# A change to a kernel

A Trainium2 kernel in Tile. Each change is traced through the code before it is run; then its result is given, and at the end why.

## The kernel

This version passes the check below. Parts that the changes do not touch are left out, as marked.

~~~python
import math
from collections import deque
from contextlib import ExitStack
import concourse.bass as bass
import concourse.tile as tile
from concourse import mybir
from concourse._compat import with_exitstack
F32 = mybir.dt.float32
BF = mybir.dt.bfloat16
I32 = mybir.dt.int32
U16 = mybir.dt.uint16
U32 = mybir.dt.uint32
AF = mybir.ActivationFunctionType
# ... lines 14 to 19 stand in the diff
D = 256
HEADS = 4
HD = 32
NE = 8
# ... lines 24 to 34 stand in the diff
               w_out, b_out, rw, w1, b1, w2, b2, out):
    nc = tc.nc
    N = x.shape[0]
    E = src.shape[0]
    NB = (N + P - 1) // P
    tail = N - (NB - 1) * P
    EP = max(p for p in range(1, P + 1) if E % p == 0)
    EC = E // EP
    NCH = max(c for c in range(1, 6) if EC % c == 0)
    CW = EC // NCH
    NS = (E + NB * (P - 1)) // P
    groups = [(b, min(G, NB - b)) for b in range(0, NB, G)]
    falling = [(max(NB - r - G, 0), min(G, NB - r)) for r in range(0, NB, G)]
    NG = len(groups)
    NC = (NS + P - 1) // P
    FAR = 1 << 21
    def ends_by(r):
# ... lines 52 to 58 stand in the diff
    y_tab = [dram.tile([NB * P, D], F32, name=f"y{i}") for i in range(3)]
    z_tab = [dram.tile([NB * P, D], F32, name=f"z{i}") for i in range(3)]
    xT_tab = dram.tile([P, 2, NB * P], F32, name="xT_tab")
    xa_tab = dram.tile([NB * P, D], F32, name="xa_tab")
    def rows(t, b, n):
        return t[b * P:(b + n) * P, :].rearrange("(j p) d -> p j d", p=P)
    def load_x(t, b, n):
        if b + n < NB or tail == P:
            nc.sync.dma_start(t[:, :n, :], rows(x, b, n))
            return
        nc.vector.memset(t, 0.0)
        if n > 1:
            nc.sync.dma_start(t[:, :n - 1, :], rows(x, b, n - 1))
        nc.sync.dma_start(t[:tail, n - 1, :], x[N - tail:N, :])
    def spread(t):
        return bass.AP(tensor=t.tensor, offset=t.offset,
                       ap=[[0, P], [D, t.shape[0]], [1, D]])
    diff = consts.tile([P, P], I32, name="diff")
    nc.gpsimd.iota(diff, pattern=[[1, P]], base=0, channel_multiplier=-1)
    ident = consts.tile([P, P], F32, name="ident")
    nc.vector.tensor_scalar(ident, diff, 0.0, None, op0=OP.is_equal)
    cols = consts.tile([P, P], F32, name="cols")
    nc.gpsimd.iota(cols, pattern=[[1, P]], base=0, channel_multiplier=0,
# ... lines 82 to 90 stand in the diff
    bo_sb = consts.tile([P, 1, D], F32, name="bo_sb")
    m2_sb = consts.tile([P, 2, D], F32, name="m2_sb")
    wlr_sb = consts.tile([P, 3, 2, 2 * D], F32, name="wlr_sb")
    wq_sb = consts.tile([P, 2, HEADS * HD], F32, name="wq_sb")
    wk_sb = consts.tile([P, 2, HEADS * HD], F32, name="wk_sb")
    wv_sb = consts.tile([P, 2, HEADS * HD], F32, name="wv_sb")
    wo_sb = consts.tile([P, D], F32, name="wo_sb")
    slot_stack = ctx.enter_context(ExitStack())
    slotp = slot_stack.enter_context(tc.tile_pool(name="slotp", bufs=1, side="right"))
    where = slotp.tile([1, NS], I32, name="where")
    other = slotp.tile([1, 1], I32, name="other")
    src_of = slotp.tile([P, NC * P], I32, name="src_of")
    dst_of = slotp.tile([P, NC * P], F32, name="dst_of")
# ... lines 104 to 112 left out
    def normed(o, t, mv, rs, n):
        nc.vector.reciprocal(rs[:, :n], rs[:, :n])
        for j in range(n):
            nc.vector.tensor_scalar(o[:, j, :], t[:, j, :], mv[:, j, 0:1], rs[:, j:j + 1],
                                    op0=OP.subtract, op1=OP.mult)
    def linear(psum, bufs, pool, layer, w, hT, b, n):
        yz, late = None, None
        def evict(j, yz, p):
            nc.scalar.copy(yz[:, j % 2, :D], p[:, :D])
            nc.vector.tensor_add(yz[:, j % 2, D:], p[:, D:], bl_sb[:, layer, :])
            if j % 2 == 1 or j == n - 1:
                m = j % 2 + 1
                nc.sync.dma_start(rows(y_tab[layer], b + j + 1 - m, m), yz[:, :m, :D])
                nc.sync.dma_start(rows(z_tab[layer], b + j + 1 - m, m), yz[:, :m, D:])
        for j in range(n):
            if j % 2 == 0:
                yz = pool.tile([P, 2, 2 * D], F32, name="yz", tag="t_d")
            p = psum.tile([P, 2 * D], F32, name="p_mm", tag="p_mm", bufs=bufs)
# ... lines 131 to 133 left out
            if late:
                evict(*late)
            late = j, yz, p
# ... lines 137 to 139 left out
    with ExitStack() as first:
        sort = first.enter_context(tc.tile_pool(name="sort", bufs=1))
        work = first.enter_context(tc.tile_pool(name="work", bufs=2))
        psum = first.enter_context(tc.tile_pool(name="psum1", bufs=1, space=PSUM))
# ... lines 144 to 192 left out
        unsorted = nc.values_load(fall_i[0:1, 0:1], min_val=0, max_val=P,
                                  skip_runtime_bounds_check_because="a count of partitions")
        def place_all():
# ... lines 196 to 211 left out
            ends = sort.tile([EP, NB + 1], F32, name="ends_e")
# ... lines 213 to 224 left out
            for c in range(NCH):
# ... lines 226 to 235 left out
                at = work.tile([EP, CW], I32, name="at", tag="t2", bufs=1)
                nc.vector.tensor_copy(at, pos)
                for i in range(CW):
# ... lines 239 to 242 left out
                    tc.declare_no_dep(st.ins, group="edges",
                                      reason="each edge has a place of its own")
# ... lines 245 to 279 left out
        nc.vector.tensor_scalar(row0, row0, float(P), None, op0=OP.mult)
        row_i = sort.tile([NB + 1, 1], I32, name="row_i")
        nc.vector.tensor_copy(row_i, row0)
        near = sort.tile([NB + 1, P, 2], I32, name="near")
        nc.gpsimd.indirect_dma_start(
            out=near.rearrange("p c t -> p (c t)"), out_offset=None, in_=edges,
            in_offset=bass.IndirectOffsetOnAxis(ap=row_i[:, 0:1], axis=0))
        start_c = sort.tile([P, 1], F32, name="start_c")
        nc.vector.memset(start_c, 0.0)
        near_lt = sort.tile([NB + 1, P], F32, name="near_lt")
        nc.vector.tensor_scalar(near_lt, near[:, :, 1], first_of[:NB + 1], None,
                                op0=OP.is_lt, op1=OP.add, accum_out=start_c[:NB + 1])
        nc.vector.tensor_add(start_c[:NB + 1], start_c[:NB + 1], row0)
        turn_i = sort.tile([P, NB + 1], I32, name="turn_i")
        nc.gpsimd.iota(turn_i, pattern=[[1, NB + 1]], base=-NB, channel_multiplier=1)
        turn = sort.tile([P, NB + 1], F32, name="turn")
        nc.vector.tensor_scalar(turn, turn_i, 0.0, None, op0=OP.is_equal)
        p_st = psum.tile([P, NB + 1], F32, name="p_st", tag="p_sm")
        nc.tensor.matmul(p_st, start_c.to_broadcast([P, P]), turn, start=True, stop=True)
        starts = sort.tile([P, NB + 1], F32, name="starts")
        nc.vector.tensor_copy(starts, p_st)
        n_i = sort.tile([P, NB], I32, name="n_i")
        nc.vector.tensor_sub(n_i, starts[:, :NB], starts[:, 1:])
        nc.vector.tensor_scalar(n_i, n_i, float(P - 1), None, op0=OP.add)
        nc.vector.tensor_scalar(n_i, n_i, 7, None, op0=OP.logical_shift_right)
        slots = sort.tile([P, NB], F32, name="slots")
        nc.vector.tensor_copy(slots, n_i)
        ends = sort.tile([P, NB], F32, name="ends")
        nc.vector.tensor_tensor_scan(ends, ones[:, :NB], slots, 0.0, op0=OP.mult, op1=OP.add)
        shift = sort.tile([P, NB], F32, name="shift")
        nc.vector.tensor_sub(shift, slots, ends)
        nc.vector.scalar_tensor_tensor(shift, shift, float(P), starts[:, 1:],
                                       op0=OP.mult, op1=OP.add)
        step = sort.tile([P, NB], F32, name="step")
        nc.vector.memset(step[:, NB - 1:], float(FAR))
        nc.vector.tensor_sub(step[:, :NB - 1], shift[:, 1:], shift[:, :NB - 1])
        p_en = psum.tile([P, P], F32, name="p_en", tag="p_sm")
        nc.tensor.transpose(p_en[:NB, :], ends, ident)
        end_c = sort.tile([NB, 1], F32, name="end_c")
        nc.vector.tensor_copy(end_c, p_en[:NB, 0:1])
        for s0 in range(0, NS, 512):
            n = min(512, NS - s0)
            nums = work.tile([NB, 512], F32, name="nums", bufs=1)
            nc.gpsimd.iota(nums, pattern=[[1, 512]], base=s0, channel_multiplier=0,
                           allow_small_or_imprecise_dtypes=True)
            past = work.tile([NB, 512], F32, name="past", bufs=1)
            nc.vector.tensor_scalar(past, nums, end_c, None, op0=OP.is_ge)
            p_blk = psum.tile([1, 512], F32, name="p_blk", tag="p_sm")
# ... lines 328 to 343 stand in the diff
        slot_no = sort.tile([P, NC], F32, name="slot_no")
        nc.gpsimd.iota(slot_no, pattern=[[P, NC]], base=0, channel_multiplier=1,
                       allow_small_or_imprecise_dtypes=True)
        for c in range(NC):
            past = work.tile([P, NB], F32, name="past_c")
            nc.vector.tensor_scalar(past, ends, slot_no[:, c:c + 1], None, op0=OP.is_le)
            of = work.tile([P, 2], F32, name="of")
            nc.vector.reduce_sum(of[:, 0:1], past, axis=AX.X)
            nc.vector.tensor_mul(past, past, step)
            nc.vector.reduce_sum(of[:, 1:2], past, axis=AX.X)
            nc.vector.scalar_tensor_tensor(of[:, 1:2], slot_no[:, c:c + 1], float(P), of[:, 1:2],
                                           op0=OP.mult, op1=OP.add)
            nc.vector.tensor_scalar(of[:, 1:2], of[:, 1:2], shift[:, 0:1], float(E),
                                    op0=OP.add, op1=OP.min)
            of_i = work.tile([P, 1], I32, name="of_i")
            nc.vector.tensor_copy(of_i, of[:, 1:2])
            nc.vector.tensor_scalar(of[:, 0:1], of[:, 0:1], -float(P), float((NB - 1) * P),
                                    op0=OP.mult, op1=OP.add)
            got = work.tile([P, P, 2], I32, name="got")
            nc.gpsimd.indirect_dma_start(
                out=got.rearrange("p c t -> p (c t)"), out_offset=None, in_=edges,
                in_offset=bass.IndirectOffsetOnAxis(ap=of_i[:, 0:1], axis=0))
            got_f = work.tile([P, 2, P], F32, name="got_f")
            nc.vector.tensor_copy(got_f[:, 0, :], got[:, :, 0])
            nc.vector.tensor_scalar(got_f[:, 1, :], got[:, :, 1], of[:, 0:1], None,
                                    op0=OP.subtract)
            for t, to in ((0, src_of), (1, dst_of)):
                p_t = psum.tile([P, P], F32, name="p_t", tag="p_mm", bufs=5)
                nc.tensor.transpose(p_t, got_f[:, t, :], ident)
                nc.vector.tensor_copy(to[:, c * P:(c + 1) * P], p_t)
        for b, n in falling[EARLY:]:
            first_norm(b, n)
    def slot(layer, s, at, to_of, msgs, work, psum):
        w = W if layer == 0 else D
        msg = msgs[s % len(msgs)]
        nc.gpsimd.indirect_dma_start(
            out=msg[:, :D], out_offset=None, in_=y_tab[layer],
            in_offset=bass.IndirectOffsetOnAxis(ap=src_of[:, s:s + 1], axis=0))
        hot = work.tile([P, P], F32, name="hot", bufs=6)
        nc.vector.tensor_scalar(hot, cols, dst_of[:, s:s + 1], None, op0=OP.is_equal)
        p = psum.tile([P, W], F32, name="p_agg", bufs=2)
# ... lines 385 to 394 stand in the diff
        if layer == 0:
            nc.vector.tensor_scalar(inv[:, r0:r0 + n], sums[:, :n, D], 1.0, None, op0=OP.max)
            nc.vector.reciprocal(inv[:, r0:r0 + n], inv[:, r0:r0 + n])
            m = work.tile([P, G, D], F32, name="mean", tag="t_a")
        for j in range(n):
            i = n - 1 - j
            if layer == 0:
                nc.vector.tensor_scalar(m[:, j, :], sums[:, i, :D], inv[:, r0 + i:r0 + i + 1], None,
                                        op0=OP.mult)
            else:
                nc.vector.scalar_tensor_tensor(h[:, j, :], sums[:, i, :D],
                                               inv[:, r0 + i:r0 + i + 1], h[:, j, :],
                                               op0=OP.mult, op1=OP.add)
        nc.vector.memset(sums if layer == 0 else sums[:, :n, :D], 0.0)
        if layer == 0:
            return m
        if layer == 2:
            nc.sync.dma_start(rows(z_tab[2], b, n), h[:, :n, :])
        else:
            nc.vector.scalar_tensor_tensor(h[:, :n, :], h[:, :n, :], SLOPE, h[:, :n, :],
                                           op0=OP.mult, op1=OP.max)
        return h
    def turned(t, n, work, psum, tag):
        tT = work.tile([P, 2, G * P], F32, name="turned", tag=tag)
        ps = []
        for k in range(2):
            p_tr = psum.tile([P, G * P], F32, name="p_tr", tag=("p_tr", "p_sm")[k], bufs=1)
            for j in range(n):
                nc.tensor.transpose(p_tr[:, j * P:(j + 1) * P], t[:, j, k * P:(k + 1) * P], ident)
# ... lines 424 to 437 stand in the diff
                                         wlr_sb[:, 0, k, :D], start=(k == 0), stop=(k == 1))
                yield 0.9 * nj
                hs = h[:, j0:j0 + nj, :]
                nc.vector.tensor_add(hs, hs, p[:, :nj, :])
                nc.vector.scalar_tensor_tensor(hs, hs, SLOPE, hs, op0=OP.mult, op1=OP.max)
        hT = yield from turned(h, n, work, psum, "t_c")
        yield from linear(psum, 2, work, layer + 1, wlr_sb[:, layer + 1], hT, b, n)
# ... lines 445 to 454 left out
    def first_products(b, n, a, work, psum):
        valid = min(N - b * P, n * P)
        xn = work.tile([P, G, D], F32, name="xn", tag="t_d")
        nc.sync.dma_start(xn[:, :n, :], rows(y_tab[0], b, n))
        yield 1.0
        xT = yield from turned(xn, n, work, psum, "t_c")
        nc.sync.dma_start(xT_tab[:, :, b * P:(b + n) * P], xT[:, :, :n * P])
        p_k = psum.tile([P, G * P], F32, name="p_k", tag="p_mm", bufs=2)
# ... lines 463 to 467 left out
        nc.vector.reduce_max(new[:, 0:1], p_k[:, :valid], axis=AX.X)
        nc.vector.tensor_max(new[:, 0:1], new[:, 0:1], a.top)
        nc.vector.tensor_scalar(new[:, 1:2], new[:, 0:1], -1.0, None, op0=OP.mult)
        v = a.value[a.turn]
        a.turn = 1 - a.turn
        p_v = psum.tile([P, G, P], F32, name="p_v", tag="p_mm", bufs=2)
# ... lines 474 to 479 left out
        nc.scalar.activation(eT[:, :n * P], p_k[:, :n * P], AF.Exp, bias=new[:, 1:2])
        nc.scalar.activation(new[:, 2:3], a.top, AF.Exp, bias=new[:, 1:2])
        nc.scalar.copy(v[:, :n, :P], p_v[:, :n, :])
        nc.vector.tensor_copy(a.top, new[:, 0:1])
        z = work.tile([P, G, D], F32, name="z0", tag="t_a")
# ... lines 485 to 491 stand in the diff
                                     wlr_sb[:, 0, k, D:], start=(k == 0), stop=(k == 1))
            yield 0.9 * nj
            nc.vector.tensor_add(z[:, j0:j0 + nj, :], p[:, :nj, :],
                                 bl_sb[:, 0:1, :].to_broadcast([P, nj, D]))
        nc.sync.dma_start(rows(z_tab[0], b, n), z[:, :n, :])
        p_e = psum.tile([P, G * P], F32, name="p_e", tag="p_tr", bufs=1)
# ... lines 498 to 503 left out
        p_ctx = psum.tile([P, P + 1], F32, name="p_ctx", tag="p_sm", bufs=1)
# ... lines 505 to 509 left out
        nc.vector.scalar_tensor_tensor(a.ctx, a.ctx, new[:, 2:3], p_ctx, op0=OP.mult, op1=OP.add)
        yield 0.0
    def context(a, work, psum):
        rsum = work.tile([P, 1], F32, name="rsum")
        nc.vector.reciprocal(rsum, a.ctx[:, P:])
        ctx_bd = work.tile([P, P], F32, name="ctx_bd", tag="hot", bufs=6)
        nc.vector.memset(ctx_bd, 0.0)
        for h in range(HEADS):
            s = slice(h * HD, (h + 1) * HD)
            nc.vector.tensor_scalar(ctx_bd[s, s], a.ctx[s, s], rsum[s], HD ** -0.5,
                                    op0=OP.mult, op1=OP.mult)
        p_ct = psum.tile([P, P], F32, name="p_ct", tag="p_sm", bufs=1)
        nc.tensor.transpose(p_ct, ctx_bd, ident)
        ctx_t = work.tile([P, P], F32, name="ctx_t", tag="hot", bufs=6)
        nc.vector.tensor_copy(ctx_t, p_ct)
        p_cw = psum.tile([P, D], F32, name="p_cw", tag="p_sm", bufs=1)
        nc.tensor.matmul(p_cw, ctx_t, wo_sb, start=True, stop=True)
        cw = work.tile([P, D], F32, name="cw", tag="eT", bufs=1)
        nc.vector.tensor_copy(cw, p_cw)
        for k in range(2):
            p_q = psum.tile([P, P], F32, name="p_q", tag="p_sm", bufs=1)
            nc.tensor.transpose(p_q, wq_sb[:, k, :], ident)
            wqT = work.tile([P, P], F32, name="wqT", tag="hot", bufs=6)
            nc.vector.tensor_copy(wqT, p_q)
            p_m = psum.tile([P, D], F32, name="p_m", tag="p_sm", bufs=1)
            nc.tensor.matmul(p_m, wqT, cw, start=True, stop=True)
            nc.vector.tensor_copy(m2_sb[:, k, :], p_m)
    def attended(b, n, work, psum):
        xT = work.tile([P, 2, G * P], F32, name="xT1", tag="t_b")
        nc.sync.dma_start(xT[:, :, :n * P], xT_tab[:, :, b * P:(b + n) * P])
        xa = work.tile([P, G, D], F32, name="xa", tag="t_a")
        load_x(xa, b, n)
        yield 1.0
        yield 1.0
        nc.vector.tensor_add(xa[:, :n, :], xa[:, :n, :], bo_sb.to_broadcast([P, n, D]))
        for j0 in range(0, n, 2):
            nj = min(2, n - j0)
            p = psum.tile([P, 2, D], F32, name="p_a", tag="p_y", bufs=2)
            for j in range(j0, j0 + nj):
                for k in range(2):
                    nc.tensor.matmul(p[:, j - j0, :], xT[:, k, j * P:(j + 1) * P], m2_sb[:, k, :],
                                     start=(k == 0), stop=(k == 1))
            yield 0.9 * nj
            nc.vector.tensor_add(xa[:, j0:j0 + nj, :], xa[:, j0:j0 + nj, :], p[:, :nj, :])
        nc.sync.dma_start(rows(xa_tab, b, n), xa[:, :n, :])
        yield 0.0
    def softmaxed(b, n, e):
        work, psum = e.work, e.psum
        xt = work.tile([P, G, D], F32, name="x3", tag="t_a")
        nc.sync.dma_start(xt[:, :n, :], rows(xa_tab, b, n))
        o = work.tile([P, G, D], F32, name="o3", tag="t_d")
        nc.sync.dma_start(o[:, :n, :], rows(z_tab[2], b, n))
# ... lines 562 to 573 left out
        for _ in range(4):
            yield 0.0
        nc.vector.tensor_sub(low[:, :n], low[:, :n], tot[:, :n])
        for j in range(n):
            nc.vector.scalar_tensor_tensor(xt[:, j, :], o[:, j, :], low[:, j:j + 1], xt[:, j, :],
                                           op0=OP.add, op1=OP.add)
            if j % 2 == 1:
                yield 0.0
        mv, rs = norm_stats(work, xt, n)
        yield 0.0
        yield 0.0
        normed(o, xt, mv, rs, n)
        yield 0.0
        tT = yield from turned(o, n, work, psum, "t_b")
        nc.vector.tensor_add(xt[:, :n, :], xt[:, :n, :], o[:, :n, :])
        p_r = psum.tile([P, G, NE], F32, name="p_r", tag="p_sm", bufs=1)
        for j in range(n):
            for k in range(2):
                nc.tensor.matmul(p_r[:, j, :], tT[:, k, j * P:(j + 1) * P], e.rw[:, k, :],
                                 start=(k == 0), stop=(k == 1))
        yield 2.0
# ... lines 595 to 598 left out
        nc.vector.tensor_sub(lg[:, :n], lg[:, :n], mx[:, :n].to_broadcast([P, n, NE]))
# ... lines 600 to 611 left out
        nc.vector.reciprocal(den[:, :n], den[:, :n])
        nc.vector.tensor_mul(v8[:, :n, 0:2], v8[:, :n, 0:2], den[:, :n].to_broadcast([P, n, 2]))
# ... lines 614 to 616 left out
        nums = cols[:, :NE].rearrange("p (o e) -> p o e", o=1)
        for i, t in ((0, comb), (1, pick)):
            nc.vector.tensor_tensor(t[:, :n], nums.to_broadcast([P, n, NE]),
                                    i8f[:, :n, i:i + 1].to_broadcast([P, n, NE]), OP.is_equal)
            nc.vector.tensor_mul(t[:, :n], t[:, :n],
                                 v8[:, :n, i:i + 1].to_broadcast([P, n, NE]))
# ... lines 623 to 625 left out
        p_c = psum.tile([G * NE, P], F32, name="p_c", tag="p_sm", bufs=1)
        nc.tensor.transpose(p_c[:n * NE], comb[:, :n].rearrange("p j e -> p (j e)"), ident)
        yield 0.3
        combT = work.tile([G * NE, P], F32, name="combT")
        nc.scalar.copy(combT[:n * NE], p_c[:n * NE])
        yield 0.0
        for j0 in range(0, n, 2):
            nj = min(2, n - j0)
            p_b = psum.tile([P, 2, D], F32, name="p_b", tag=("p_tr", "p_sm")[j0 // 2 % 2], bufs=1)
            for j in range(j0, j0 + nj):
                nc.tensor.matmul(p_b[:, j - j0, :], combT[:n * NE], e.b2[:n * NE, j, :],
                                 start=True, stop=True)
            yield 0.45 * nj
            nc.vector.tensor_add(xt[:, j0:j0 + nj, :], xt[:, j0:j0 + nj, :], p_b[:, :nj, :])
        e.made.append((b, n, xt, tT, comb))
        yield 0.0
    def store(b, n, xt):
        if b + n < NB or tail == P:
            nc.sync.dma_start(rows(out, b, n), xt[:, :n, :])
        else:
            if n > 1:
                nc.sync.dma_start(rows(out, b, n - 1), xt[:, :n - 1, :])
            nc.sync.dma_start(out[N - tail:N, :], xt[:tail, n - 1, :])
    def expert_steps(e):
        work, psum = e.work, e.psum
        before, late, head, stored = [], [], None, None
        def go_on():
            nonlocal head
            if head is None and e.ready and not e.made and not stored:
                head = softmaxed(*e.ready.popleft(), e)
            if head is None:
                return -1.0
            cost = next(head, None)
            if cost is None:
                head = None
                return 0.0
            return cost
        def weigh():
            while late:
                p, xt, comb, i, j0, m = late.pop(0)
                for j in range(j0, j0 + m):
                    nc.vector.scalar_tensor_tensor(xt[:, j, :], p[:, j - j0, :], comb[:, j, i:i + 1],
                                                   xt[:, j, :], op0=OP.mult, op1=OP.add)
        def outer(half):
            cost = 0.0
            if before:
                hT, b, n, xt, comb, i = before[0]
                j0, m = 2 * half, min(2, n - 2 * half)
                if m > 0:
                    p = psum.tile([P, 2, D], F32, name="p_y", bufs=2)
                    for j in range(j0, j0 + m):
                        for k in range(2):
                            nc.tensor.matmul(p[:, j - j0, :], hT[:, k, j * P:(j + 1) * P],
                                             e.w2[:, i, k, :], start=(k == 0), stop=(k == 1))
                    late.append((p, xt, comb, i, j0, m))
                    cost = 0.9 * m
                if half == 1:
                    before.pop(0)
            return cost
        while True:
            while not e.made:
                cost = go_on()
                if cost >= 0:
                    yield cost
                    continue
                if before:
                    for half in range(2):
                        cost = outer(half)
# ... lines 694 to 701 left out
            b, n, xt, tT, comb = e.made.popleft()
            for i in range(NE):
                hT = work.tile([P, 2, G * P], F32, name="hT3", tag="t_c")
                for m in range(2):
# ... lines 706 to 713 left out
                    cost = outer(m)
# ... lines 715 to 719 left out
                    cost = go_on()
                    if cost > 0:
                        yield cost
                before.append((hT, b, n, xt, comb, i))
            stored = b, n, xt
    class Experts:
        def __init__(self, big, work, psum):
            self.work, self.psum = work, psum
            self.ready, self.made, self.last = deque(), deque(), False
            self.w1 = big.tile([P, NE, 2, D], F32, name="w1_sb")
            self.w2 = big.tile([P, NE, 2, D], F32, name="w2_sb")
            self.rw = big.tile([P, 2, NE], F32, name="rw_sb")
            nc.scalar.dma_start(self.rw, rw)
            self.b1 = big.tile([P, NE, 2], F32, name="b1_sb")
            nc.scalar.dma_start(self.b1, b1)
            self.b2 = big.tile([G * NE, G, D], F32, name="b2_sb")
            nc.vector.memset(self.b2, 0.0)
            for j in range(G):
                nc.scalar.dma_start(self.b2[j * NE:(j + 1) * NE, j, :], b2)
            for e in range(NE):
                nc.scalar.dma_start(self.w1[:, e], w1[:, e])
                nc.scalar.dma_start(self.w2[:, e], w2[:, e])
    def open_pool(stack, name, **kw):
        return stack.enter_context(tc.tile_pool(name=name, **{"bufs": 1, **kw}))
    def take_messages(lists, n):
        msgs = [lists.tile([P, W], F32, name=f"msg{i}") for i in range(n)]
        for msg in msgs:
            nc.vector.memset(msg[:, D:], 1.0)
        return msgs
    def run(steps):
        for _ in steps:
            pass
    def one_by_one():
        with ExitStack() as stack:
            aggp = open_pool(stack, "agg")
            agg = aggp.tile([P, NB * W], F32, name="agg")
            aggv = agg.rearrange("p (b w) -> p b w", w=W)
            inv = aggp.tile([P, NB], F32, name="inv")
            nc.vector.memset(agg, 0.0)
            nc.vector.tensor_scalar(where, where, float(W), None, op0=OP.mult)
            with ExitStack() as inner:
                lists = open_pool(inner, "lists")
                work = open_pool(inner, "work2", bufs=2)
                psum = open_pool(inner, "psum2", space=PSUM)
                a = Attention(lists)
                msgs = take_messages(lists, 8)
# ... lines 766 to 772 stand in the diff
                    for b, n in falling:
                        if layer == 0:
                            run(first_products(b, n, a, work, psum))
                        elif layer == 1:
                            run(attended(b, n, work, psum))
                        r0 = NB - b - n
                        h = work.tile([P, G, D], F32, name="h")
                        nc.sync.dma_start(h[:, :n, :], rows(z_tab[layer], b, n))
                        m = finish(layer, b, n, aggv[:, r0:r0 + n], inv, work, h)
                        if layer < 2:
                            run(products(layer, b, n, m, h, work, psum))
        with ExitStack() as inner:
            e = Experts(open_pool(inner, "big"), open_pool(inner, "work3", bufs=2),
                        open_pool(inner, "psum3", space=PSUM))
            e.ready.extend(falling)
# ... lines 788 to 888 stand in the diff
    with chosen.Else():
        on_the_way()
    slot_stack.close()
def arrange(i):
# ... lines 893 to 899 left out
    return {
# ... lines 901 to 903 left out
        "wlr": np.ascontiguousarray(np.stack(
            [halves(np.concatenate([wl.T, wr.T], axis=1)) for wl, _, wr in gnn], axis=1)),
        "bl": np.stack([bl for _, bl, _ in gnn]),
# ... lines 907 to 912 left out
        "w1": np.ascontiguousarray(np.stack([halves(w) for w in a["L0_ffn_w1"]], axis=1)),
        "b1": np.ascontiguousarray(a["L0_ffn_b1"].reshape(NE, 2, P).transpose(2, 0, 1)),
        "w2": np.ascontiguousarray(np.stack([halves(w) for w in a["L0_ffn_w2"]], axis=1)),
        "b2": np.ascontiguousarray(a["L0_ffn_b2"]),
    }
def kernel(**inputs):
    import concourse.bacc as bacc
    from concourse.bass_utils import run_bass_kernel_spmd
# ... lines 921 to 929 left out
~~~

## The check

Each version is built for the chip and then run in the instruction-level simulator with its race detector on. The run must end, and the outputs must be finite and agree with the reference within bounds. A version can fail by a data race, a semaphore race, a deadlock, NaN or inf, wrong values, a read of memory that it has not written, or a refusal by the build. The simulator fills memory that was never written with NaN and refuses most reads of bytes that still belong to an earlier tile. Tile gives a tile its slot at its first write; tiles of one tag take their slots in the order in which the code first writes them, while other ready work may be reordered; a deadlock over slots is found when the kernel is built.

## Change 1, to the kernel above

~~~diff
--- before.py
+++ after.py
@@ -14,6 +14,8 @@
 OP = mybir.AluOpType
 AX = mybir.AxisListType
 DVE = mybir.EngineType.DVE
+PE = mybir.EngineType.PE
+SYNC = mybir.DependencyInfo(mybir.DependencyClass.Sync, mybir.DependencyReason.DATA)
 PSUM = bass.MemoryType.PSUM
 DRAM = bass.MemoryType.DRAM
 P = 128
@@ -24,11 +26,15 @@
 EPS = 1e-5
 SLOPE = 0.01
 G = 4
-RING = 16
+RING = 4
 W = D + 1
 AHEAD = 8
 EARLY = 10
 MSGS = 32
+FEW = 4
+HOTS = 3
+BACK = 4
+REST = 2
 SHARE = (0.7, 0.5, 1.0)
 @with_exitstack
 def gps_kernel(ctx: ExitStack, tc: tile.TileContext, x, src, dst, wlr, bl, wq, wk, wv,
@@ -52,7 +58,7 @@
         p = 1 - math.sqrt((NB - r) * P / (NB * P)) if r < NB else 1.0
         spread = math.sqrt(E * p * (1 - p)) / P
         return int(E * p / P + r / 2 + 4.5 * math.hypot(spread, math.sqrt(r / 12)) + 2)
-    due = [min(ends_by(min(r + G, NB)), NS) for r in range(0, NB, G)]
+    due = [min(ends_by(r + 1), NS) for r in range(NB)]
     consts = ctx.enter_context(tc.tile_pool(name="consts", bufs=1))
     dram = ctx.enter_context(tc.tile_pool(name="dram", bufs=1, space=DRAM))
     edges = dram.tile([E + P, 2], I32, name="edges")
@@ -82,9 +88,9 @@
                    allow_small_or_imprecise_dtypes=True)
     ones = consts.tile([P, P], F32, name="ones")
     nc.vector.memset(ones, 1.0)
-    due_sb = consts.tile([1, NG], F32, name="due_sb")
-    for g in range(NG):
-        nc.gpsimd.memset(due_sb[:, g:g + 1], float(due[g]))
+    due_sb = consts.tile([1, NB], F32, name="due_sb")
+    for r in range(NB):
+        nc.gpsimd.memset(due_sb[:, r:r + 1], float(due[r]))
     eps = consts.tile([P, 1], F32, name="eps")
     nc.vector.memset(eps, EPS)
     bl_sb = consts.tile([P, 3, D], F32, name="bl_sb")
@@ -328,16 +334,12 @@
             nc.tensor.matmul(p_blk, ones[:NB, 0:1], past, start=True, stop=True)
             nc.vector.tensor_scalar(where[:, s0:s0 + n], p_blk[:, :n], float(NB - 1), None,
                                     op0=OP.min)
-        late = sort.tile([1, 2 * NG], F32, name="late")
+        late = sort.tile([1, 2 * NB], F32, name="late")
         nc.vector.memset(late, 0.0)
-        full = NB // G
-        by_g = ends[0:1, :full * G].rearrange("p (g r) -> p g r", r=G)[:, :, G - 1]
-        nc.vector.tensor_tensor(late[:, :full], by_g, due_sb[:, :full], OP.is_gt)
-        if NG > full:
-            nc.vector.tensor_tensor(late[:, full:NG], ends[0:1, NB - 1:], due_sb[:, full:], OP.is_gt)
-        back = RING // G - 1
-        nc.vector.tensor_tensor(late[:, NG:NG + full - back], by_g[:, back:],
-                                due_sb[:, :full - back], OP.is_le)
+        nc.vector.tensor_tensor(late[:, :NB], ends[0:1, :], due_sb, OP.is_gt)
+        back = RING - 1
+        nc.vector.scalar_tensor_tensor(late[:, NB:2 * NB - back], due_sb[:, :NB - back],
+                                       float(BACK), ends[0:1, back:], op0=OP.add, op1=OP.is_gt)
         any_late = sort.tile([1, 1], F32, name="any_late")
         nc.vector.tensor_reduce(any_late, late, AX.X, OP.max)
         nc.vector.tensor_copy(other, any_late)
@@ -385,10 +387,10 @@
         nc.tensor.matmul(p[:, :w], hot, msg[:, :w], start=True, stop=True)
         to = to_of[:, bass.ds(at, w)]
         nc.vector.tensor_add(to, to, p[:, :w])
-    def addresses(s, n, held):
+    def addresses(s, n, held, engine, pitch):
         _, at = nc.values_load_multi_w_load_instructions(
-            where[0:1, s:min(s + AHEAD, n)], engines=[DVE], min_val=0,
-            max_val=(held - 1) * W, skip_runtime_bounds_check_because="clamped above")
+            where[0:1, s:min(s + AHEAD, n)], engines=[engine], min_val=0,
+            max_val=(held - 1) * pitch, skip_runtime_bounds_check_because="clamped above")
         return at
     def finish(layer, b, n, sums, inv, work, h):
         r0 = NB - b - n
@@ -424,14 +426,15 @@
             ps.append(p_tr)
             nc.scalar.copy(tT[:, k, :n * P], p_tr[:, :n * P])
             yield 0.45
-        yield 0.0
+        for _ in range(REST):
+            yield 0.0
         return tT
     def products(layer, b, n, m, h, work, psum):
         if layer == 0:
             mT = yield from turned(m, n, work, psum, "t_b")
             for j0 in range(0, n, 2):
                 nj = min(2, n - j0)
-                p = psum.tile([P, 2, D], F32, name="p_l", tag="p_y", bufs=2)
+                p = psum.tile([P, 2, D], F32, name="p_l", tag="p_mm", bufs=2)
                 for j in range(j0, j0 + nj):
                     for k in range(2):
                         nc.tensor.matmul(p[:, j - j0, :], mT[:, k, j * P:(j + 1) * P],
@@ -485,7 +488,7 @@
         late = None
         for j0 in range(0, n, 2):
             nj = min(2, n - j0)
-            p = psum.tile([P, 2, D], F32, name="p_z", tag="p_y", bufs=2)
+            p = psum.tile([P, 2, D], F32, name="p_z", tag="p_mm", bufs=2)
             for j in range(j0, j0 + nj):
                 for k in range(2):
                     nc.tensor.matmul(p[:, j - j0, :], xT[:, k, j * P:(j + 1) * P],
@@ -766,7 +769,7 @@
                 for layer in range(3):
                     for s in range(NS):
                         if s % AHEAD == 0:
-                            at = addresses(s, NS, NB)
+                            at = addresses(s, NS, NB, DVE, W)
                         slot(layer, s, at[s % AHEAD], agg, msgs, work, psum)
                     if layer == 1:
                         context(a, work, psum)
@@ -788,101 +791,147 @@
             e.last = True
             run(expert_steps(e))
     def on_the_way():
+        last = due[-1]
         with ExitStack() as stack:
             lists = open_pool(stack, "lists_w")
             work = open_pool(stack, "work_w", bufs=2)
-            psum = open_pool(stack, "psum_w", space=PSUM)
-            ring = lists.tile([P, RING * W], F32, name="ring")
-            rings = ring.rearrange("p (b w) -> p b w", w=W)
             inv = lists.tile([P, NB], F32, name="inv_w")
-            nc.vector.memset(ring, 0.0)
             nc.vector.tensor_scalar(where, where, RING - 1, None, op0=OP.bitwise_and)
-            nc.vector.tensor_scalar(where, where, float(W), None, op0=OP.mult)
+            nc.vector.tensor_scalar(where, where, 2.0 * D, None, op0=OP.mult)
             a = Attention(lists)
             msgs = take_messages(lists, MSGS)
-            e = Experts(lists, work, psum)
+            e = Experts(lists, work, None)
             stack.enter_context(tc.manual_schedule())
-            last = due[-1]
             for layer in range(3):
-                w = W if layer == 0 else D
-                hots, sums, zs, at = {}, {}, {}, ()
-                now, soon, later, made = None, deque(), deque(), -1
-                def make_hot(s):
-                    hot = work.tile([P, P], F32, name="hot", bufs=6)
-                    nc.vector.tensor_scalar(hot, cols, dst_of[:, s:s + 1], None, op0=OP.is_equal)
-                    hots[s] = hot
-                def add(s):
-                    nonlocal at
-                    if s % AHEAD == 0:
-                        at = addresses(s, last, RING)
-                    to = ring[:, bass.ds(at[s % AHEAD], w)]
-                    nc.vector.tensor_add(to, to, sums.pop(s)[:, :w])
-                def complete(g):
-                    b, n = falling[g]
-                    i = (g * G) % RING
-                    h = zs.pop(g)
-                    m = finish(layer, b, n, rings[:, i:i + n], inv, work, h)
-                    if layer < 2:
-                        soon.append((-1, products(layer, b, n, m, h, work, psum)))
-                    else:
-                        e.ready.append((b, n))
-                def step():
-                    nonlocal now, made
-                    while True:
-                        if now is None:
-                            if not soon and not later:
-                                return None
-                            now = (soon or later).popleft()
-                        cost = next(now[1], None)
-                        if cost is None:
-                            made = max(made, now[0])
-                            now = None
-                        else:
-                            return None if cost < 0 else max(cost, 0.35)
-                if layer == 0:
-                    later.extend((g, first_products(b, n, a, work, psum))
-                                 for g, (b, n) in enumerate(falling))
-                elif layer == 1:
-                    context(a, work, psum)
-                    later.extend((g, attended(b, n, work, psum))
-                                 for g, (b, n) in enumerate(falling))
+                with ExitStack() as own:
+                    psum = open_pool(own, f"psum_w{layer}", space=PSUM)
+                    e.psum = psum
+                    on_the_way_of(layer, last, work, psum, inv, msgs, a, e)
+    def on_the_way_of(layer, last, work, psum, inv, msgs, a, e):
+        w, pitch = (W, 2 * D) if layer == 0 else (D, D)
+        if layer == 1:
+            nc.vector.tensor_scalar(where, where, 0.5, None, op0=OP.mult)
+        acc = psum.tile([P, RING * pitch], F32, name="acc")
+        products_at, evicts = f"products{layer}", f"evicts{layer}"
+        hots, made_of, cleared, taken, zs, at = {}, {}, {}, {}, {}, ()
+        now, soon, later, made = None, deque(), deque(), -1
+        def sums_of(r):
+            return acc[:, (r % RING) * pitch:(r % RING) * pitch + w]
+        def make_hots(s):
+            n = min(FEW, last - s)
+            hot = work.tile([P, FEW, P], F32, name="hots", bufs=HOTS + 1)
+            nc.vector.tensor_tensor(
+                hot[:, :n, :], cols.rearrange("p (o c) -> p o c", o=1).to_broadcast([P, n, P]),
+                dst_of[:, s:s + n].rearrange("p (n o) -> p n o", o=1).to_broadcast([P, n, P]),
+                OP.is_equal)
+            for i in range(n):
+                hots[s + i] = hot[:, i, :]
+        def gather(s):
+            got = nc.gpsimd.indirect_dma_start(
+                out=msgs[s % MSGS][:, :D], out_offset=None, in_=y_tab[layer],
+                in_offset=bass.IndirectOffsetOnAxis(ap=src_of[:, s:s + 1], axis=0))
+            if s >= MSGS:
+                last_reader = [made_of[s - MSGS + FEW - 1]] if s % FEW == 0 else []
+                for ins in last_reader:
+                    tc.add_manual_dep(got.ins, ins.name, SYNC, reason="reads the messages before")
+                tc.declare_no_dep(got.ins, group=products_at, keep=last_reader,
+                                  reason="behind that of the first of these slots")
+        def product(s):
+            nonlocal at
+            if s % AHEAD == 0:
+                at = addresses(s, last, RING, PE, pitch)
+            got = nc.tensor.matmul(acc[:, bass.ds(at[s % AHEAD], w)], hots.pop(s),
+                                   msgs[s % MSGS][:, :w], start=False, stop=True,
+                                   skip_group_check=True)
+            ready = cleared.pop(s, [])
+            for ins in ready:
+                tc.add_manual_dep(got.ins, ins.name, SYNC, reason="its memory is used from here on")
+            tc.declare_no_dep(got.ins, group=evicts, keep=ready,
+                              reason="only blocks that are not yet taken up are added to")
+            tc.add_to_no_dep_group(products_at, got.ins)
+            made_of[s] = got.ins
+        def take_up(r):
+            g, i = divmod(r, G)
+            b, n = falling[g]
+            j = n - 1 - i
+            if layer == 0:
+                if i == 0:
+                    taken[g] = work.tile([P, G, D], F32, name="mean")
+                nc.vector.tensor_scalar(inv[:, r:r + 1], sums_of(r)[:, D:], 1.0, None, op0=OP.max)
+                nc.vector.reciprocal(inv[:, r:r + 1], inv[:, r:r + 1])
+                got = nc.vector.tensor_scalar(taken[g][:, j, :], sums_of(r)[:, :D],
+                                              inv[:, r:r + 1], None, op0=OP.mult)
+            else:
+                h = zs[g][:, j, :]
+                got = nc.vector.scalar_tensor_tensor(h, sums_of(r), inv[:, r:r + 1], h,
+                                                     op0=OP.mult, op1=OP.add)
+            tc.add_to_no_dep_group(evicts, got.ins)
+            got = nc.vector.memset(sums_of(r), 0.0)
+            tc.add_to_no_dep_group(evicts, got.ins)
+            cleared.setdefault(due[r] + BACK, []).append(got.ins)
+            if i < n - 1:
+                return
+            h = zs.pop(g)
+            if layer == 1:
+                nc.vector.scalar_tensor_tensor(h[:, :n, :], h[:, :n, :], SLOPE, h[:, :n, :],
+                                               op0=OP.mult, op1=OP.max)
+            if layer < 2:
+                soon.append((-1, products(layer, b, n, taken.pop(g, h), h, work, psum)))
+            else:
+                nc.sync.dma_start(rows(z_tab[2], b, n), h[:, :n, :])
+                e.ready.append((b, n))
+        def load_z(g):
+            b, n = falling[g]
+            zs[g] = work.tile([P, G, D], F32, name="h", bufs=3)
+            nc.sync.dma_start(zs[g][:, :n, :], rows(z_tab[layer], b, n))
+        def step():
+            nonlocal now, made
+            while True:
+                if now is None:
+                    if not soon and not later:
+                        return None
+                    now = (soon or later).popleft()
+                cost = next(now[1], None)
+                if cost is None:
+                    made = max(made, now[0])
+                    now = None
                 else:
-                    later.append((NG, expert_steps(e)))
-                credit, g = 0.0, 0
-                for s in range(2):
-                    make_hot(s)
-                for s in range(last + 2):
-                    if s < last:
-                        nc.gpsimd.indirect_dma_start(
-                            out=msgs[s % MSGS][:, :D], out_offset=None, in_=y_tab[layer],
-                            in_offset=bass.IndirectOffsetOnAxis(ap=src_of[:, s:s + 1], axis=0))
-                        if s + 2 < last:
-                            make_hot(s + 2)
-                        p = psum.tile([P, W], F32, name="p_agg", bufs=2)
-                        nc.tensor.matmul(p[:, :w], hots.pop(s), msgs[s % MSGS][:, :w],
-                                         start=True, stop=True)
-                        sums[s] = p
-                    if 1 <= s <= last:
-                        add(s - 1)
-                    for i, d in enumerate(due):
-                        if max(d - 8, 20) == s:
-                            while layer == 0 and made < i:
-                                step()
-                            b, n = falling[i]
-                            zs[i] = work.tile([P, G, D], F32, name="h", bufs=3)
-                            nc.sync.dma_start(zs[i][:, :n, :], rows(z_tab[layer], b, n))
-                    while g < NG and due[g] + 1 == s:
-                        complete(g)
-                        g += 1
-                    credit = min(credit + SHARE[layer], 4.0)
-                    while credit > 0:
-                        cost = step()
-                        if cost is None:
-                            break
-                        credit -= cost
-                e.last = layer == 2
-                while step() is not None:
-                    pass
+                    return None if cost < 0 else max(cost, 0.35)
+        if layer == 0:
+            later.extend((g, first_products(b, n, a, work, psum))
+                         for g, (b, n) in enumerate(falling))
+        elif layer == 1:
+            context(a, work, psum)
+            later.extend((g, attended(b, n, work, psum)) for g, (b, n) in enumerate(falling))
+        else:
+            later.append((NG, expert_steps(e)))
+        z_by = [max(due[min(g * G + G, NB) - 1 if layer == 0 else g * G] - 8, 0) for g in range(NG)]
+        credit, r, g = 0.0, 0, 0
+        nc.vector.memset(acc, 0.0)
+        for s in range(0, HOTS * FEW, FEW):
+            make_hots(s)
+        for s in range(last):
+            gather(s)
+            if s % FEW == 0 and s + HOTS * FEW < last:
+                make_hots(s + HOTS * FEW)
+            product(s)
+            while g < NG and z_by[g] <= s:
+                while layer == 0 and made < g:
+                    step()
+                load_z(g)
+                g += 1
+            while r < NB and due[r] == s + 1:
+                take_up(r)
+                r += 1
+            credit = min(credit + SHARE[layer], 4.0)
+            while credit > 0:
+                cost = step()
+                if cost is None:
+                    break
+                credit -= cost
+        e.last = layer == 2
+        while step() is not None:
+            pass
     with tc.If(nc.values_load(other[0:1, 0:1], min_val=0, max_val=1,
                               skip_runtime_bounds_check_because="a flag") > 0) as chosen:
         one_by_one()
~~~

### Trace

1. Hunks in order.
- Constants: `PE`, `SYNC`, `RING` 16→4, `FEW=4`, `HOTS=3`, `BACK=4`, `REST=2`.
- `due` and `due_sb` become per block, NB entries.
- `late` is `[1, 2*NB]` with two new tests; it sets `other`, the branch flag.
- `addresses` takes an engine and a pitch.
- `turned` yields twice at its end.
- `p_l` and `p_z` move from tag `p_y` to `p_mm`.
- `one_by_one` passes `DVE, W`.
- `on_the_way`: the SBUF `ring` goes; each layer gets its own PSUM pool with a tile `acc`, accumulated by matmuls at a register offset; new tags `hots`, `mean`; groups `products{layer}` and `evicts{layer}` drop dependencies.

2. PSUM banks. Layer 0: `acc` is 4×512 fp32 = 8 KiB = 4 banks, `p_mm` 2, `p_tr` 1, `p_sm` 1, total 8. Layer 1: `acc` is 4×256 fp32 = 2 banks, `p_y` 2, `p_mm` 2, `p_tr`, `p_sm`, total 8. Layer 2: `acc` 2, `p_y` 2, `p_tr`, `p_sm` give 6; the tag of the first expert matmul is left out. `psum2`: `p_agg` 2, `p_mm` 2, `p_y` 2, `p_tr`, `p_sm` give 8.

3. Retagging with two `p_mm` slots. Can `p_z` need the slot of a tile whose reader comes later? `p_k` is read by the `Exp` activation and `p_v` by `nc.scalar.copy(v...)`, both written ahead of the `z0` loop. `step` holds one generator in `now` until it ends, so `p_l` never falls between them. Closed.

4. SBUF. Added: `hots` 4×2048 B and `mean` 2×4096 B, 16384 B. Removed: `ring`, 16×257×4 = 16448 B. The net change is small.

5. Offsets. `where & 3` times 512 gives 0, 512, 1024, 1536, and `max_val` is 3×512. With w = 257 each output ends inside its bank. Layer 1 halves `where` once: 0, 256, 512, 768, with `max_val` 768; layer 2 keeps those values. The last column, 768+256 = 1024, equals the width of `acc`.

6. Accumulation without `start`. `nc.vector.memset(acc, 0.0)` comes before the first product, and each `take_up` zeroes `sums_of(r)`. The Trainium skill, "PSUM — Partial Sum Buffer", names a zero memset with no `first_mm` as a working trn2 idiom: adding to zero and overwriting agree. No other tile shares the banks of `acc`, so no foreign `start=True` clears its bits. Values hold.

7. Hots. The prologue makes slots 0–11 in three tiles. At s=0 `make_hots(12)` takes the fourth. At s=4 `make_hots(16)` needs the tile of slots 0–3, whose readers `product(0..3)` are already written. Near the end `n = min(FEW, last - s)` bounds the slice. Both inputs start at partition 0. No deadlock arises here.

8. Message reuse. `gather(32)` overwrites `msgs[0]` and waits on `made_of[3]`. `gather(33..35)` keep no wait on products 1–3. The Trainium skill, "TensorE: Matmul & The Clock Gate", states that matmuls finish in program order, so product 3 covers 0–3. The Trainium skill, "DMA: Bandwidth & Descriptors", places a DMA's semaphore wait on the issuing sequencer before dispatch, so 33–35 leave the Pool queue behind that wait. At s=36 the wait is on `made_of[7]`, covering 36–39. This hazard is covered.

9. Ring reuse by address. Block r+4 reuses the columns of block r. Its first slot is `ends[r+3]`. The second `late` test, `due[r] + BACK > ends[r+3]`, sends the run to `one_by_one`; otherwise that slot is at least `due[r]+4`, where `cleared.pop(s)` adds a wait on the memset, and later matmuls start behind it. The first test gives `ends[r] <= due[r]`, so block r is complete when `take_up(r)` follows `product(due[r]-1)`. That read keeps its dependency on earlier matmuls, since in `on_the_way_of` only matmuls and gathers call `declare_no_dep`. Bytes are ordered.

10. The same window by bank. Products `due[r]` to `due[r]+3` carry `declare_no_dep(got.ins, group=evicts, keep=[])` and write blocks r+1 to r+3. In layer 0 those are banks (r+1..r+3)%4, never r%4: no conflict. In layers 1 and 2 the pitch is 256 fp32 = 1 KiB, so ring places 0 and 1 lie in the first bank of `acc`, places 2 and 3 in the second. With r=0, `scalar_tensor_tensor(h, sums_of(r), ...)` reads columns 0–255 and the memset writes them, while a product for block 1 writes columns 256–511 of that bank on all 128 partitions. With r=1 the partner is block 4; with r=2 it is block 3. The PSUM page cited in step 6 warns that two engines on one bank and quadrant collide even at disjoint columns.

11. Does another line order them? In layers 1 and 2 both VectorE instructions on `acc` join `evicts`; the `max` on column D that stays outside the group exists only in layer 0. The `hots` tile for slot `due[r]` was made at least 12 slots earlier, ahead of `take_up(r)` on VectorE, so waiting for it gives no order. The gathers wait on matmuls only. A `step()` after `take_up` can put a TensorE instruction behind later VectorE work, but only when credit is positive and that step has such a wait. Over NB blocks and two layers, a window without it, with the live block in the sharing place, is very likely. Nothing printed closes this: a bank conflict between TensorE and VectorE.

12. Which branch runs. N and E are not given, so `other` cannot be computed. The margin in `ends_by` plus `BACK` must fit within three blocks of slots. If it does not, `one_by_one` runs; its changes are the retagging, the extra yield of `turned` and an equivalent `addresses` call, with `due` affecting only the flag.

13. Remaining places. `mean` has two slots and `h` three: group g's first write needs `products` of g−2 already written, which depends on `credit` and on unknown counts; `soon` goes ahead of `later`, which favours it. `taken.pop(g, h)` yields the mean in layer 0 and an unused `h` in layer 1. `inv[:, r:r+1]` is written in layer 0 for every r before later layers read it. Each `take_up` instruction has one PSUM input and fp32 writes. Whether a matmul output may take a register offset, the Trainium skill does not say.

14. Weighing. Space, offsets, values and byte-level ordering close. A refusal of the register-offset matmul or a slot deadlock would come first, at build, but neither follows from the printed lines. The fault that does follow is step 10: unordered TensorE writes against VectorE reads and memsets in a shared bank, first reachable in layer 1, provided `on_the_way` is taken. A pass needs the fallback branch. The forecast is a data race in the form of a PSUM bank conflict on `acc`.

Verdict before the run: it fails with a data race (chance of passing: 22 in 100).

### Result

The version failed with a data race.

~~~text
PsumBankConflict: PSUM bank conflict (core 0): DVE READ(acc_87024) and the earlier PE WRITE(acc_87024) both use PSUM bank 0, partitions 0-31, and nothing orders them: the earlier instruction is PE instruction #3318 and engine DVE is only synchronized with PE instructions through #3316.
Prior Instruction I-87187 :  PE Matmult wait:S[DMASW5_49]>=6720 out=[dt.float32@acc_87024_set:R[PE_tmp_162778][[1024, 128], [1, 256]]] in=[dt.float32@msg13_72488_set:[[257, 128], [1, 256]], dt.float32@hots_87065_set+128:[[512, 128], [1, 128]]] start_tensor_calc=False stop_tensor_calc=True tile_size=(128, 128) tile_position=(0, 0)  update:S[PE_49]++1
Current Instruction I-87170 : DVE TensorScalarPtr wait:S[PE_49]>=3417 out=[dt.float32@h_87109_set+768:[[1024, 128], [1, 256]]] in=[dt.float32@acc_87024_set:[[1024, 128], [1, 256]], dt.float32@inv_w_72464_set:[[98, 128], [1, 1]], dt.float32@h_87109_set+768:[[1024, 128], [1, 256]]] op0=AluOpType.mult reverse0=False op1=AluOpType.add reverse1=False apply_transpose=False is_tensor_scalar_addr=False is_scalar_tensor_tensor=True is_tensor_tensor_scan=False negate_second_output=False  update:S[DVE_49]++1
~~~

## Trying a fix

Step 10 found this: `acc_87024` rows hold 1024 columns, pitch 256. I-87170 is `take_up` reading place 0; I-87187, PE #3318, is a later product in bank 0, unordered. Layers 1 and 2 need the memset's wait at slot `due[r]`; four banks would rest on unprinted expert tags.

~~~diff
--- before.py
+++ after.py
@@ -869,5 +869,5 @@
             got = nc.vector.memset(sums_of(r), 0.0)
             tc.add_to_no_dep_group(evicts, got.ins)
-            cleared.setdefault(due[r] + BACK, []).append(got.ins)
+            cleared.setdefault(due[r] + (BACK if layer == 0 else 0), []).append(got.ins)
             if i < n - 1:
                 return
~~~

In layers 1 and 2 `product(due[r])` now waits on the memset that ends `take_up(r)`; VectorE's queue puts the read before it and TensorE's queue puts later products behind it. Earlier products stay ordered by the read's own dependency. The new waits point only backwards in program order, so they close no cycle unless a slot wait (step 13) points forwards, and no space changes. Layer 0 keeps its window, one bank per place. The remaining risk is a later fault in layers 1 or 2 that this one hid. Chance of passing: 80 in 100.

The patched version passed the check.

The run confirms that the wait at slot `due[r]` closes the fault, and no hidden later fault showed; the patched version was not run on a chip. The patch cures: the bank's read and memset now precede every later product. It gives up the `BACK` slots of overlap in layers 1 and 2, also for products bound for the other bank. The remark that four banks rest on expert tags is wrong for layer 1: there `p_y`, `p_mm`, `p_tr` and `p_sm` already take six of the eight banks, so `acc` cannot have four. For layer 2 it rests on left-out lines. The memset is the last access to `acc` in `take_up(r)`, but not always its last instruction.

## Why change 1 failed

The rule comes from the PSUM page cited in step 6: order between TensorE and VectorE is owed per bank and quadrant, even at disjoint columns. Before the change each product had its own `p_agg` tile, with Tile's dependencies kept, and the sums lay in `ring` in SBUF, where no bank rule applies. Where the accesses overlap in time, a chip would be harmed (not run): status 1004, wrong reads, mostly dropped memsets.

The trace in hindsight. Step 10 decided it, with the right pair, bank arithmetic and cause; step 11 found no ordering line.

A false phrase, step 11: "The gathers wait on matmuls only". They also depend on the DMA stores into `y_tab[layer]` and the writes of `src_of`; none of these follows `take_up(r)` of that layer, so the finding stands. Step 13 has two more slips that did not bear on the result: with three slots, `h` of group g waits on the readers of group g−3, not g−2, and the `reciprocal`, the memset and layer 1's `SLOPE` instruction in `take_up` have no PSUM input.

Settled by the runs: `on_the_way` was taken (step 12), NB is 98 (`inv_w` row), the build accepted the register-offset matmul, the banks fit, and no slot deadlock arose (step 13). The register-offset output on a chip is not run. Step 2's layer 2 total and step 3 rested partly on left-out lines.

To carry over. When a change drops Tile's dependencies between two engines' accesses to one PSUM tile, map the offsets to 2 KiB banks for every layer's shape and check that accesses left unordered share no bank within one 32-partition quadrant, not merely no columns.
